# A change to a kernel

A Trainium2 kernel in raw Bass. Each change is traced through the code before it is run; then its result is given, and at the end why.

## The kernel

This version passes the check below.

~~~python
from contextlib import ExitStack
from itertools import combinations
import concourse.bass as bass
from concourse import mybir
F32 = mybir.dt.float32
F16 = mybir.dt.float16
F32R = mybir.dt.float32r
I32 = mybir.dt.int32
ALU = mybir.AluOpType
ACT = mybir.ActivationFunctionType
P = 128
QUAD = 32
PER_GRAM = P // QUAD
N_ONE_HOT = 9
PART_FROM = 3
WARM_UP = (20, 14)
TABLE_RING = 5
TABLE_K = 8
ACT_BLOCK = TABLE_K - 1
ONE_HOT_ROWS = 2048
def plan_tables(vocab):
    least = min(vocab)
    small = [f for f in range(len(vocab)) if vocab[f] == least and least % TABLE_K == 0 and least < ONE_HOT_ROWS]
    def runs_without(one_hot):
        runs = []
        for f in range(len(vocab)):
            if f in one_hot:
                continue
            if runs and runs[-1][-1] == f - 1 and len(runs[-1]) < 4:
                runs[-1].append(f)
            else:
                runs.append([f])
        return runs
    choices = [(*(f for f in fs if f != part), part) for fs in combinations(small, N_ONE_HOT) for part in fs]
    one_hot = min(choices, key=lambda fs: len(runs_without(fs)) + len(runs_without(fs[:-1])))
    return one_hot, runs_without(one_hot[:-1]), runs_without(one_hot)
def dlrm_tower_kernel(nc, bottom, ids, tables, w1, b1, w2, b2, w3, out):
    B, FEAT = ids.shape
    D = bottom.shape[1]
    N1, N2 = w1.shape[1], w2.shape[1]
    CHUNKS = B // P
    COLS = FEAT - 1
    TILES = -(-COLS // PER_GRAM)
    STAGED = TILES // 2
    LONG = COLS % PER_GRAM or PER_GRAM
    FIRST_TILE = [int(r >= LONG) for r in range(PER_GRAM)]
    FREE_ROW = STAGED * PER_GRAM + STAGED * PER_GRAM - LONG
    FREE = QUAD - FREE_ROW
    def place(f):
        t, r = divmod(f - 1, PER_GRAM)
        return r, FIRST_TILE[r] + t
    for f in range(1, FEAT):
        if place(f)[1] < STAGED:
            assert f <= FREE and f + STAGED * PER_GRAM <= FREE_ROW
    assert 2 * STAGED < TILES and COLS < QUAD
    GROUPS = P // PER_GRAM
    GSTEP = 128
    PER_UNIT = 8
    UNITS = GROUPS // PER_UNIT
    GRAM_ROWS = P - QUAD + COLS
    K1 = N1 // P
    PAIR_ROWS = FEAT * (FEAT - 1) // 2
    BANK = 512
    one_hot, *early_late = plan_tables([t.shape[0] for t in tables])
    runs = [early_late[c >= PART_FROM] for c in range(CHUNKS)]
    LAST = CHUNKS - 1
    *most, end_run = runs[LAST]
    runs[LAST] = [*most, end_run[:-1], end_run[-1:]]
    RUNS = [len(runs[c]) for c in range(CHUNKS)]
    LATE_RUNS = [2 * (c == LAST) for c in range(CHUNKS)]
    EARLY_RUNS = min(N_ONE_HOT - 1, RUNS[0])
    slot = {f: i for i, f in enumerate(f for run in runs[0] for f in run)}
    TBL_ROWS = tables[one_hot[0]].shape[0]
    TP = TBL_ROWS // TABLE_K
    TP16 = TP // 16 * 16
    BIAS_ROW = P - 1
    def chunks_of(n):
        return range(PART_FROM if n == N_ONE_HOT - 1 else 0, CHUNKS)
    def samples_of(n):
        return slice(chunks_of(n)[0] * P, B)
    pt_order = [("ids", 0), ("ids", 1)]
    for n in range(N_ONE_HOT):
        pt_order += [("ids", n + 2)] * (n + 2 < N_ONE_HOT) + [(0, n - 1)] * (0 < n <= EARLY_RUNS)
    pt_order += [(c, i) for c in range(CHUNKS) for i in range(RUNS[c]) if (c, i) >= (0, EARLY_RUNS)]
    with ExitStack() as ctx:
        def sb(name, shape, dt=F32):
            return ctx.enter_context(nc.sbuf_tensor(name, shape, dt))
        def ps(name, shape):
            return ctx.enter_context(nc.psum_tensor(name, shape, F32))
        def sem(name):
            return ctx.enter_context(nc.semaphore(name))
        ids_sb = sb("ids_sb", [P, CHUNKS * FEAT], I32)
        ids_h = sb("ids_h", [P, N_ONE_HOT, CHUNKS], F16)
        ids_b = sb("ids_b", [P, 2, B])
        row_i = sb("row_i", [P, TABLE_K], I32)
        row_f = sb("row_f", [P, TABLE_K])
        tbl = sb("tbl", [P, TABLE_RING, TABLE_K, D])
        high = sb("high", [P, 2, TABLE_K, D], F32R)
        low = sb("low", [P, 2, TABLE_K, D], F32R)
        hot = sb("hot", [P, 2, TABLE_K, B], F32R)
        away = sb("away", [P, B])
        rows = sb("rows", [P, 2, len(slot), D])
        ET = sb("ET", [P, CHUNKS, P, QUAD])
        Z = sb("Z", [P, 2, TILES, P])
        W1Z = sb("W1Z", [P, TILES - STAGED, N1])
        W1A = sb("W1A", [P, N1])
        W1B = sb("W1B", [P, N1])
        W1AB = sb("W1AB", [P, N1])
        W2S = sb("W2S", [P, K1, N2])
        W3S = sb("W3S", [P, N2])
        b2_sb = sb("b2_sb", [P, N2])
        ident = sb("ident", [P, P])
        ident_h = sb("ident_h", [P, P], F16)
        ones = sb("ones", [1, P])
        warm = sb("warm", [P, P], F16)
        bot = sb("bot", [P, CHUNKS, D])
        botT = sb("botT", [P, CHUNKS, P])
        H1T = sb("H1T", [P, K1, P])
        H2 = sb("H2", [P, N2])
        prod = sb("prod", [P, N2])
        y = sb("y", [P, CHUNKS])
        pT = [ps(f"pT{i}", [P, BANK]) for i in range(2)]
        pG = [ps(f"pG{i}", [P, PER_UNIT * GSTEP]) for i in range(2)]
        pH = ps("pH", [P, K1 * P])
        pF = ps("pF", [P, N2])
        spare_use = (LAST, RUNS[LAST] - 2)
        pH_last = pT[pt_order.index(spare_use) % 2]
        ids_in = sem("ids_in")
        tbl_in = [sem(f"tbl_in_{n}") for n in range(N_ONE_HOT)]
        bot_in = sem("bot_in")
        w1ab_in = sem("w1ab_in")
        weights_in = sem("weights_in")
        w1z_in = sem("w1z_in")
        rows_in = [[sem(f"rows_in_{c}_{i}") for i in range(RUNS[c])] for c in range(CHUNKS)]
        ident_zero = sem("ident_zero")
        ident_done = sem("ident_done")
        ident_h_done = sem("ident_h_done")
        row_i_done = sem("row_i_done")
        row_f_done = sem("row_f_done")
        ids_h_done = sem("ids_h_done")
        ids_spread = sem("ids_spread")
        ids_b_done = sem("ids_b_done")
        high_done = sem("high_done")
        low_done = sem("low_done")
        hot_done = sem("hot_done")
        away_done = sem("away_done")
        hot_act_done = sem("hot_act_done")
        looked_up = sem("looked_up")
        lookup_moved = sem("lookup_moved")
        pads_done = sem("pads_done")
        w1z_zeroed = sem("w1z_zeroed")
        w1ab_done = sem("w1ab_done")
        bot_transposed = sem("bot_transposed")
        bot_moved = sem("bot_moved")
        transposed = sem("transposed")
        et_act = sem("et_act")
        et_dve = sem("et_dve")
        grams = sem("grams")
        z_act = sem("z_act")
        z_dve = sem("z_dve")
        packed_long = sem("packed_long")
        packed_short = sem("packed_short")
        packed_pool = sem("packed_pool")
        warm_done = sem("warm_done")
        dense1 = sem("dense1")
        z_zeroed = sem("z_zeroed")
        ones_done = sem("ones_done")
        h1_done = sem("h1_done")
        dense2 = sem("dense2")
        h2_done = sem("h2_done")
        y_done = sem("y_done")
        out_done = sem("out_done")
        block = ctx.enter_context(nc.Block())
        def mover(i):
            return (et_dve, et_act)[i % 2]
        def moved_until(c, i):
            return sum(len(range(i % 2, RUNS[b], 2)) for b in range(c)) + i // 2 + 1
        def transposed_until(c, i):
            return sum(RUNS[:c]) + i + 1
        def pack(eng, c, r):
            return eng.dma_start(Z[QUAD * r + FREE_ROW:QUAD * (r + 1), c % 2, STAGED + FIRST_TILE[r]:2 * STAGED, :],
                                 Z[QUAD * r:QUAD * r + FREE, c % 2, FIRST_TILE[r]:STAGED, :])
        @block.sync
        def _(sp):
            sp.dma_start(ids_sb[:, :], ids.rearrange("(p c) f -> p (c f)", c=CHUNKS)).then_inc(ids_in, 16)
            for n, f in enumerate(one_hot):
                if n >= TABLE_RING:
                    sp.wait_ge(low_done, n - TABLE_RING + 1)
                t = tables[f].rearrange("(p k) d -> p k d", k=TABLE_K)
                sp.dma_start(tbl[0:TP16, n % TABLE_RING, :, :], t[0:TP16, :, :]).then_inc(tbl_in[n], 16)
                sp.dma_start(tbl[TP16:TP, n % TABLE_RING, :, :], t[TP16:TP, :, :]).then_inc(tbl_in[n], 16)
                if n == 1:
                    sp.dma_start(bot[:, :, :], bottom.rearrange("(p c) d -> p c d", c=CHUNKS)).then_inc(bot_in, 16)
            sp.dma_start(W1A[:, :], w1[0:D, :]).then_inc(w1ab_in, 16)
            sp.dma_start(W1B[:, :], w1[D + PAIR_ROWS:D + PAIR_ROWS + D, :]).then_inc(w1ab_in, 16)
            sp.wait_ge(w1z_zeroed, TILES - STAGED)
            for f in range(1, FEAT):
                r, t = place(f)
                to, row = (t, QUAD * r + FREE_ROW) if t < STAGED else (t - STAGED, QUAD * r)
                at = D + f * (f - 1) // 2
                sp.dma_start(W1Z[row:row + f, to, :], w1[at:at + f, :]).then_inc(w1z_in, 16)
            sp.dma_start(W1Z[BIAS_ROW:BIAS_ROW + 1, TILES - 1 - STAGED, :], b1.rearrange("(a n) -> a n", a=1)).then_inc(w1z_in, 16)
            sp.dma_start(b2_sb[:, :], b2.rearrange("(a n) -> a n", a=1).to_broadcast([P, N2])).then_inc(weights_in, 16)
            sp.dma_start(W2S[:, :, :], w2.rearrange("(k p) n -> p k n", p=P)).then_inc(weights_in, 16)
            sp.dma_start(W3S[:, :], w3.rearrange("n a -> a n").to_broadcast([P, N2])).then_inc(weights_in, 16)
            for c in range(CHUNKS):
                sp.wait_ge(z_dve, (c + 1) * UNITS)
                sp.wait_ge(z_act, (c + 1) * UNITS)
                for r in range(PER_GRAM - (c == LAST)):
                    pack(sp, c, r).then_inc(packed_long if r < LONG else packed_short, 16)
            sp.wait_ge(y_done, CHUNKS)
            sp.dma_start(out.rearrange("(p c) a -> p (c a)", c=CHUNKS), y[:, :]).then_inc(out_done, 16)
            sp.wait_ge(out_done, 16)
        @block.gpsimd
        def _(pool):
            pool.wait_ge(ident_zero, 1)
            pool.affine_select(out=ident[:, :], in_=ident[:, :], compare_op=ALU.not_equal, fill=1.0,
                               base=0, pattern=[[-1, P]], channel_multiplier=1).then_inc(ident_done, 1)
            pool.iota(row_i[:, :], pattern=[[1, TABLE_K]], base=0, channel_multiplier=TABLE_K).then_inc(row_i_done, 1)
            pool.wait_ge(ids_in, 16)
            for c in range(CHUNKS):
                for i, run in enumerate(runs[c]):
                    if c >= 2:
                        pool.wait_ge(transposed, transposed_until(c - 2, max(
                            j for j, before in enumerate(runs[c - 2]) if set(before) & set(run))))
                    for f in run:
                        pool.indirect_dma_start(
                            out=rows[:, c % 2, slot[f], :], out_offset=None, in_=tables[f][:, :],
                            in_offset=bass.IndirectOffsetOnAxis(ap=ids_sb[:, c * FEAT + f:c * FEAT + f + 1], axis=0),
                        ).then_inc(rows_in[c][i], 16)
            pool.wait_ge(z_dve, CHUNKS * UNITS)
            pool.wait_ge(z_act, CHUNKS * UNITS)
            pack(pool, LAST, PER_GRAM - 1).then_inc(packed_pool, 16)
        def move_run(engine_copy, eng, c, i):
            eng.wait_ge(transposed, transposed_until(c, i))
            f0, n = runs[c][i][0], len(runs[c][i])
            engine_copy(ET[:, c, :, f0:f0 + n].rearrange("d p f -> d f p"),
                        pT[pt_order.index((c, i)) % 2][:, 0:n * P].rearrange("d (f p) -> d f p", p=P)
                        ).then_inc(mover(i), 1)
        def move_gram(engine_copy, eng, c, u, half, moved):
            eng.wait_ge(grams, c * UNITS + u + 1)
            if c >= 2 and u == 0:
                eng.wait_ge(dense1, c - 1)
            src = pG[(c * UNITS + u) % 2][:, :].rearrange("m (j n) -> m j n", n=GSTEP)
            at = u * PER_UNIT * PER_GRAM
            for s in (2 * half, 2 * half + 1):
                for r in range(PER_GRAM):
                    n = len(range(r, COLS, PER_GRAM))
                    last = engine_copy(
                        Z[QUAD * r:QUAD * r + COLS, c % 2, FIRST_TILE[r]:FIRST_TILE[r] + n, at + s:at + PER_UNIT * PER_GRAM:PER_GRAM],
                        src[QUAD * s:QUAD * s + COLS, :, COLS * s + r:COLS * s + COLS:PER_GRAM].rearrange("m j t -> m t j"))
            last.then_inc(moved, 1)
        @block.scalar
        def _(act):
            def ids_and_high(n):
                act.wait_ge(ids_spread, n + 1)
                if n >= 2:
                    act.wait_ge(hot_done, (n - 1) * ACT_BLOCK)
                nc.scalar.copy(ids_b[:, n % 2, samples_of(n)],
                               pT[pt_order.index(("ids", n)) % 2][:, samples_of(n)]).then_inc(ids_b_done, 1)
                act.wait_ge(tbl_in[n], 32)
                if n >= 2:
                    act.wait_ge(looked_up, n - 1)
                nc.scalar.copy(high[0:TP, n % 2, :, :], tbl[0:TP, n % TABLE_RING, :, :]).then_inc(high_done, 1)
            def one_hot_block(n):
                act.wait_ge(ids_b_done, n + 1)
                if n:
                    act.wait_ge(hot_act_done, n)
                else:
                    act.wait_ge(row_f_done, 1)
                nc.scalar.activation(away[0:TP, samples_of(n)], ids_b[0:TP, n % 2, samples_of(n)], ACT.Abs, scale=-1.0,
                                     bias=row_f[0:TP, ACT_BLOCK:ACT_BLOCK + 1]).then_inc(away_done, 1)
                act.wait_ge(away_done, n + 1)
                if n >= 2:
                    act.wait_ge(looked_up, n - 1)
                nc.scalar.activation(hot[0:TP, n % 2, ACT_BLOCK, samples_of(n)], away[0:TP, samples_of(n)],
                                     ACT.Relu, scale=-1.0, bias=1.0).then_inc(hot_act_done, 1)
            def move_lookup(n):
                act.wait_ge(looked_up, n + 1)
                nc.scalar.copy(ET[:, chunks_of(n)[0]:CHUNKS, :, one_hot[n]].rearrange("d c p -> d (c p)"),
                               pG[n % 2][:, samples_of(n)]).then_inc(lookup_moved, 1)
            def zero_pads(c):
                nc.scalar.memzero(ET[:, c, :, FEAT:QUAD]).then_inc(pads_done, 1)
            ids_and_high(0)
            one_hot_block(0)
            for n in range(N_ONE_HOT):
                if n + 1 < N_ONE_HOT:
                    ids_and_high(n + 1)
                    one_hot_block(n + 1)
                if n:
                    move_lookup(n - 1)
                if n >= 2 and (n - 2) % 2 == 1 and n - 2 < EARLY_RUNS:
                    move_run(nc.scalar.copy, act, 0, n - 2)
                for t in range(2 * n, min(2 * n + 2, TILES - STAGED)):
                    nc.scalar.memzero(W1Z[:, t, :]).then_inc(w1z_zeroed, 1)
                if n == 3:
                    zero_pads(0)
            move_lookup(N_ONE_HOT - 1)
            def relu_h1(c):
                act.wait_ge(dense1, c + 1)
                half = K1 // 2
                for k in (0, half):
                    src = pH[:, k * P:(k + half) * P]
                    if c == LAST and k == half:
                        act.wait_ge(dense1, c + 2)
                        src = pH_last[:, 0:half * P]
                    nc.scalar.activation(H1T[:, k:k + half, :].rearrange("n k p -> n (k p)"),
                                         src, ACT.Relu).then_inc(h1_done, 1)
            def runs_of(c, first, end):
                for i in range(first, end):
                    if i % 2 == 1:
                        move_run(nc.scalar.copy, act, c, i)
            runs_of(0, max(N_ONE_HOT - 2, 0), RUNS[0])
            for c in range(CHUNKS):
                if c == 0:
                    act.wait_ge(z_zeroed, 1)
                    act.wait_ge(ones_done, 1)
                for u in range(UNITS):
                    move_gram(nc.scalar.copy, act, c, u, 1, z_act)
                if c + 1 < CHUNKS:
                    zero_pads(c + 1)
                before = RUNS[c + 1] - LATE_RUNS[c + 1] if c < LAST else 0
                runs_of(c + 1, 0, before)
                relu_h1(c)
                if c < LAST:
                    runs_of(c + 1, before, RUNS[c + 1])
        @block.vector
        def _(dve):
            nc.vector.memset(ident[:, :], 0.0).then_inc(ident_zero, 1)
            nc.vector.memset(warm[:, :], 0.0).then_inc(warm_done, 1)
            nc.vector.memset(Z[:, :, :, :], 0.0).then_inc(z_zeroed, 1)
            dve.wait_ge(ident_done, 1)
            nc.vector.tensor_copy(ident_h[:, :], ident[:, :]).then_inc(ident_h_done, 1)
            dve.wait_ge(row_i_done, 1)
            nc.vector.tensor_copy(row_f[:, :], row_i[:, :]).then_inc(row_f_done, 1)
            dve.wait_ge(ids_in, 16)
            ids_cf = ids_sb[:, :].rearrange("p (c f) -> p c f", f=FEAT)
            for n, f in enumerate(one_hot):
                nc.vector.tensor_copy(ids_h[:, n, :], ids_cf[:, :, f]).then_inc(ids_h_done, 1)
            dve.wait_ge(z_zeroed, 1)
            nc.vector.memset(Z[P - QUAD:P, :, TILES - 1, :], 1.0).then_inc(ones_done, 1)
            nc.vector.memset(ones[:, :], 1.0).then_inc(ones_done, 1)
            dve.wait_ge(row_f_done, 1)
            for n in range(N_ONE_HOT):
                dve.wait_ge(ids_b_done, n + 1)
                if n >= 2:
                    dve.wait_ge(looked_up, n - 1)
                for k in range(ACT_BLOCK):
                    if k == TABLE_K // 2:
                        dve.wait_ge(high_done, n + 1)
                        nc.vector.tensor_tensor(low[0:TP, n % 2, :, :], tbl[0:TP, n % TABLE_RING, :, :],
                                                high[0:TP, n % 2, :, :], ALU.subtract).then_inc(low_done, 1)
                    nc.vector.tensor_scalar(hot[0:TP, n % 2, k, samples_of(n)], ids_b[0:TP, n % 2, samples_of(n)],
                                            row_f[0:TP, k:k + 1], None, ALU.is_equal).then_inc(hot_done, 1)
                if n >= 2 and (n - 2) % 2 == 0 and n - 2 < EARLY_RUNS:
                    move_run(nc.vector.tensor_copy, dve, 0, n - 2)
            def dense3(c):
                dve.wait_ge(dense2, c + 1)
                if c == 0:
                    dve.wait_ge(weights_in, 3 * 16)
                if c:
                    dve.wait_ge(y_done, c)
                h2 = pF
                if c < LAST:
                    nc.vector.tensor_tensor(H2[:, :], pF[:, :], b2_sb[:, :], ALU.add).then_inc(h2_done, 1)
                    dve.wait_ge(h2_done, c + 1)
                    h2 = H2
                nc.vector.scalar_tensor_tensor(out=prod[:, :], in0=h2[:, :], scalar=0.0, in1=W3S[:, :],
                                               op0=ALU.max, op1=ALU.mult, accum_out=y[:, c:c + 1]).then_inc(y_done, 1)
            def runs_of(c, first, end):
                for i in range(first, end):
                    if i % 2 == 0:
                        move_run(nc.vector.tensor_copy, dve, c, i)
            runs_of(0, max(N_ONE_HOT - 2, 0), RUNS[0])
            dve.wait_ge(bot_transposed, 1)
            nc.vector.tensor_copy(botT[:, :, :].rearrange("d c p -> d (c p)"), pH[:, :]).then_inc(bot_moved, 1)
            dve.wait_ge(w1ab_in, 32)
            nc.vector.tensor_tensor(W1AB[:, :], W1A[:, :], W1B[:, :], ALU.add).then_inc(w1ab_done, 1)
            for c in range(CHUNKS):
                for u in range(UNITS):
                    move_gram(nc.vector.tensor_copy, dve, c, u, 0, z_dve)
                if c:
                    dense3(c - 1)
                if c + 1 < CHUNKS:
                    runs_of(c + 1, 0, RUNS[c + 1])
            dense3(CHUNKS - 1)
        @block.tensor
        def _(pe):
            def free_pt(use):
                k = pt_order.index(use)
                if k >= 2:
                    before = pt_order[k - 2]
                    if before[0] == "ids":
                        pe.wait_ge(ids_b_done, before[1] + 1)
                    else:
                        pe.wait_ge(mover(before[1]), moved_until(*before))
                return pT[k % 2]
            def spread_ids(n):
                pe.wait_ge(ids_h_done, n + 1)
                bank = free_pt(("ids", n))
                for c in chunks_of(n):
                    last = nc.tensor.matmul(bank[:, c * P:(c + 1) * P], ids_h[:, n, c:c + 1].to_broadcast([P, P]),
                                            ident_h[:, :], start=True, stop=True)
                last.then_inc(ids_spread, 1)
            def transpose_run(c, i):
                pe.wait_ge(rows_in[c][i], 16 * len(runs[c][i]))
                bank = free_pt((c, i))
                for x, f in enumerate(runs[c][i]):
                    last = nc.tensor.transpose(bank[:, x * P:(x + 1) * P], rows[:, c % 2, slot[f], :], ident[:, :])
                last.then_inc(transposed, 1)
            def dense_layer2(c):
                if 0 < c < LAST:
                    pe.wait_ge(h2_done, c)
                for k in range(K1):
                    if k % (K1 // 2) == 0:
                        pe.wait_ge(h1_done, 2 * c + k // (K1 // 2) + 1)
                    last = nc.tensor.matmul(pF[:, :], H1T[:, k, :], W2S[:, k, :],
                                            start=k == 0 and c < LAST, stop=k == K1 - 1)
                last.then_inc(dense2, 1)
            pe.wait_ge(warm_done, 1)
            for x in range(sum(WARM_UP)):
                if x == WARM_UP[0]:
                    pe.wait_ge(ident_h_done, 1)
                    spread_ids(0)
                    spread_ids(1)
                nc.tensor.matmul(pF[:, 0:P], warm[:, :], warm[:, :], start=True, stop=True)
            for n in range(N_ONE_HOT):
                if n == 1:
                    pe.wait_ge(bot_in, 16)
                    for c in range(CHUNKS):
                        last = nc.tensor.transpose(pH[:, c * P:(c + 1) * P], bot[:, c, :], ident[:, :])
                    last.then_inc(bot_transposed, 1)
                if n >= 2:
                    pe.wait_ge(lookup_moved, n - 1)
                half = TABLE_K // 2
                first, second = range(half), range(half, TABLE_K)
                for x, (part, blocks) in enumerate(((high, first), (low, first), (high, second), (low, second))):
                    if x < 2:
                        pe.wait_ge((high_done, low_done)[x], n + 1)
                    for k in blocks:
                        if part is high and k < ACT_BLOCK:
                            pe.wait_ge(hot_done, n * ACT_BLOCK + k + 1)
                        elif part is high:
                            pe.wait_ge(hot_act_done, n + 1)
                        last = nc.tensor.matmul(pG[n % 2][:, samples_of(n)], part[0:TP, n % 2, k, :],
                                                hot[0:TP, n % 2, k, samples_of(n)],
                                                start=x == 0 and k == 0, stop=x == 3 and k == TABLE_K - 1)
                last.then_inc(looked_up, 1)
                if n + 2 < N_ONE_HOT:
                    spread_ids(n + 2)
                if 0 < n <= EARLY_RUNS:
                    transpose_run(0, n - 1)
            for i in range(EARLY_RUNS, RUNS[0]):
                transpose_run(0, i)
            def dense_layer1(c, weights, acts, units=range(K1), first=False, last=False):
                for k in units:
                    bank, at, clears = pH, k, k == 0
                    if c == LAST and k >= K1 // 2:
                        bank, at, clears = pH_last, k - K1 // 2, k == K1 // 2
                    done = nc.tensor.matmul(bank[:, at * P:(at + 1) * P], weights[:, k * P:(k + 1) * P], acts,
                                            start=first and clears, stop=last, skip_group_check=True)
                return done
            def dense_layer1_bottom(c, units=range(K1)):
                if c:
                    pe.wait_ge(h1_done, 2 * c)
                else:
                    pe.wait_ge(bot_moved, 1)
                    pe.wait_ge(w1ab_done, 1)
                if c == LAST and K1 - 1 in units:
                    pe.wait_ge(mover(spare_use[1]), moved_until(*spare_use))
                dense_layer1(c, W1AB, botT[:, c, :], units, first=True)
            for c in range(CHUNKS):
                if c == CHUNKS - 1:
                    dense_layer1_bottom(c, range(K1 // 2))
                pe.wait_ge(pads_done, c + 1)
                for i in range(max(RUNS[c] - 2, 0), RUNS[c]):
                    pe.wait_ge(mover(i), moved_until(c, i))
                for u in range(UNITS):
                    k = c * UNITS + u
                    if k < 2 and c < PART_FROM:
                        pe.wait_ge(lookup_moved, N_ONE_HOT - (k % 2 != (N_ONE_HOT - 1) % 2))
                    elif k == 0:
                        pe.wait_ge(lookup_moved, N_ONE_HOT)
                    if k >= 2:
                        pe.wait_ge(z_dve, k - 1)
                        pe.wait_ge(z_act, k - 1)
                    for j in range(PER_UNIT):
                        s0 = PER_GRAM * (u * PER_UNIT + j)
                        four = ET[:, c, s0:s0 + PER_GRAM, :]
                        last = nc.tensor.matmul(pG[k % 2][0:GRAM_ROWS, j * GSTEP:j * GSTEP + PER_GRAM * COLS],
                                                four.rearrange("d s f -> d (s f)")[:, 0:GRAM_ROWS], four[:, :, 1:FEAT],
                                                start=True, stop=True)
                    last.then_inc(grams, 1)
                early = list(range(RUNS[c + 1] - LATE_RUNS[c + 1])) if c < LAST else []
                def next_run():
                    if early:
                        transpose_run(c + 1, early.pop(0))
                next_run()
                if c:
                    dense_layer2(c - 1)
                if c + 1 < LAST:
                    next_run()
                dense_layer1_bottom(c, range(K1 // 2, K1) if c == LAST else range(K1))
                next_run()
                if c == 0:
                    pe.wait_ge(weights_in, 3 * 16)
                    pe.wait_ge(ones_done, 1)
                    pe.wait_ge(w1z_in, 16 * (COLS + 1))
                pe.wait_ge(z_dve, (c + 1) * UNITS)
                pe.wait_ge(z_act, (c + 1) * UNITS)
                def pairs(t, units=range(K1), last=False):
                    return dense_layer1(c, W1Z[:, t - STAGED, :], Z[:, c % 2, t, :], units, last=last)
                for t in range(2 * STAGED, TILES):
                    pairs(t)
                    next_run()
                if c == 0:
                    next_run()
                if c == LAST:
                    pe.wait_ge(ones_done, 2)
                    pe.wait_ge(h2_done, c)
                    nc.tensor.matmul(pF[:, :], ones[0:1, :], b2_sb[0:1, :], start=True, stop=False)
                pe.wait_ge(packed_long, 16 * LONG * (c + 1))
                pairs(STAGED)
                next_run()
                pe.wait_ge(packed_short, 16 * ((PER_GRAM - LONG) * (c + 1) - (c == LAST)))
                if c == LAST:
                    pe.wait_ge(packed_pool, 16)
                end_tiles = range(STAGED + 1, 2 * STAGED)
                for units in ((range(K1 // 2), range(K1 // 2, K1)) if c == LAST else (range(K1),)):
                    for t in end_tiles:
                        done = pairs(t, units, last=t == end_tiles[-1])
                        if t != end_tiles[-1]:
                            next_run()
                    done.then_inc(dense1, 1)
                if c < LAST:
                    for i in range(RUNS[c + 1] - LATE_RUNS[c + 1], RUNS[c + 1]):
                        transpose_run(c + 1, i)
            dense_layer2(LAST)
def kernel(**inputs):
    import numpy as np
    import concourse.bacc as bacc
    from concourse.bass_utils import run_bass_kernel_spmd
    n_tables = sum(name.startswith("tbl_") for name in inputs)
    names = ["r_bottom_mlp_out", "ids"] + [f"tbl_{i}" for i in range(n_tables)] + ["W_top1", "b_top1", "W_top2", "b_top2", "W_top3"]
    nc = bacc.Bacc("TRN2", target_bir_lowering=False, num_devices=1)
    arrays, aps = {}, {}
    for name in names:
        a = np.ascontiguousarray(inputs[name])
        arrays[f"in_{name}"] = a
        aps[name] = nc.dram_tensor(f"in_{name}", a.shape, mybir.dt.from_np(a.dtype), kind="ExternalInput").ap()
    out = nc.dram_tensor("out_y", (inputs["ids"].shape[0], 1), F32, kind="ExternalOutput").ap()
    dlrm_tower_kernel(nc, aps["r_bottom_mlp_out"], aps["ids"], [aps[f"tbl_{i}"] for i in range(n_tables)],
                      aps["W_top1"], aps["b_top1"], aps["W_top2"], aps["b_top2"], aps["W_top3"], out)
    r = run_bass_kernel_spmd(nc, [arrays], core_ids=[0])
    return r.results[0]["out_y"]
~~~

## The check

Each version is built for the chip and then run in the instruction-level simulator with its race detector on. The run must end, and the outputs must be finite and agree with the reference within bounds. A version can fail by a data race, a semaphore race, a deadlock, NaN or inf, wrong values, a read of memory that it has not written, or a refusal by the build. The simulator fills memory that was never written with NaN and refuses most reads of bytes that still belong to an earlier tile.

## Change 1, to the kernel above

~~~diff
--- before.py
+++ after.py
@@ -12,7 +12,7 @@
 QUAD = 32
 PER_GRAM = P // QUAD
 N_ONE_HOT = 9
-PART_FROM = 3
+PART_FROM = 2
 WARM_UP = (20, 14)
 TABLE_RING = 5
 TABLE_K = 8
@@ -68,7 +68,8 @@
     runs[LAST] = [*most, end_run[:-1], end_run[-1:]]
     RUNS = [len(runs[c]) for c in range(CHUNKS)]
     LATE_RUNS = [2 * (c == LAST) for c in range(CHUNKS)]
-    EARLY_RUNS = min(N_ONE_HOT - 1, RUNS[0])
+    EARLY_RUNS = min(N_ONE_HOT - 2, RUNS[0])
+    DVE_LATER = max(N_ONE_HOT - 5, 0)
     slot = {f: i for i, f in enumerate(f for run in runs[0] for f in run)}
     TBL_ROWS = tables[one_hot[0]].shape[0]
     TP = TBL_ROWS // TABLE_K
@@ -79,7 +80,7 @@
     def samples_of(n):
         return slice(chunks_of(n)[0] * P, B)
     pt_order = [("ids", 0), ("ids", 1)]
-    for n in range(N_ONE_HOT):
+    for n in range(N_ONE_HOT - 1):
         pt_order += [("ids", n + 2)] * (n + 2 < N_ONE_HOT) + [(0, n - 1)] * (0 < n <= EARLY_RUNS)
     pt_order += [(c, i) for c in range(CHUNKS) for i in range(RUNS[c]) if (c, i) >= (0, EARLY_RUNS)]
     with ExitStack() as ctx:
@@ -122,7 +123,9 @@
         pT = [ps(f"pT{i}", [P, BANK]) for i in range(2)]
         pG = [ps(f"pG{i}", [P, PER_UNIT * GSTEP]) for i in range(2)]
         pH = ps("pH", [P, K1 * P])
-        pF = ps("pF", [P, N2])
+        pF = ps("pF", [P, BANK])
+        h2_psum = pF[:, 0:N2]
+        looked_up_psum = [pG[n % 2] for n in range(N_ONE_HOT - 1)] + [pF]
         spare_use = (LAST, RUNS[LAST] - 2)
         pH_last = pT[pt_order.index(spare_use) % 2]
         ids_in = sem("ids_in")
@@ -206,7 +209,7 @@
             for c in range(CHUNKS):
                 sp.wait_ge(z_dve, (c + 1) * UNITS)
                 sp.wait_ge(z_act, (c + 1) * UNITS)
-                for r in range(PER_GRAM - (c == LAST)):
+                for r in [r for r in range(PER_GRAM) if (c, r) != (LAST, LONG - 1)]:
                     pack(sp, c, r).then_inc(packed_long if r < LONG else packed_short, 16)
             sp.wait_ge(y_done, CHUNKS)
             sp.dma_start(out.rearrange("(p c) a -> p (c a)", c=CHUNKS), y[:, :]).then_inc(out_done, 16)
@@ -230,7 +233,7 @@
                         ).then_inc(rows_in[c][i], 16)
             pool.wait_ge(z_dve, CHUNKS * UNITS)
             pool.wait_ge(z_act, CHUNKS * UNITS)
-            pack(pool, LAST, PER_GRAM - 1).then_inc(packed_pool, 16)
+            pack(pool, LAST, LONG - 1).then_inc(packed_pool, 16)
         def move_run(engine_copy, eng, c, i):
             eng.wait_ge(transposed, transposed_until(c, i))
             f0, n = runs[c][i][0], len(runs[c][i])
@@ -247,7 +250,8 @@
                 for r in range(PER_GRAM):
                     n = len(range(r, COLS, PER_GRAM))
                     last = engine_copy(
-                        Z[QUAD * r:QUAD * r + COLS, c % 2, FIRST_TILE[r]:FIRST_TILE[r] + n, at + s:at + PER_UNIT * PER_GRAM:PER_GRAM],
+                        Z[QUAD * r:QUAD * r + COLS, c % 2, FIRST_TILE[r]:FIRST_TILE[r] + n,
+                          at + s:at + PER_UNIT * PER_GRAM:PER_GRAM],
                         src[QUAD * s:QUAD * s + COLS, :, COLS * s + r:COLS * s + COLS:PER_GRAM].rearrange("m j t -> m t j"))
             last.then_inc(moved, 1)
         @block.scalar
@@ -278,7 +282,7 @@
             def move_lookup(n):
                 act.wait_ge(looked_up, n + 1)
                 nc.scalar.copy(ET[:, chunks_of(n)[0]:CHUNKS, :, one_hot[n]].rearrange("d c p -> d (c p)"),
-                               pG[n % 2][:, samples_of(n)]).then_inc(lookup_moved, 1)
+                               looked_up_psum[n][:, samples_of(n)]).then_inc(lookup_moved, 1)
             def zero_pads(c):
                 nc.scalar.memzero(ET[:, c, :, FEAT:QUAD]).then_inc(pads_done, 1)
             ids_and_high(0)
@@ -295,7 +299,6 @@
                     nc.scalar.memzero(W1Z[:, t, :]).then_inc(w1z_zeroed, 1)
                 if n == 3:
                     zero_pads(0)
-            move_lookup(N_ONE_HOT - 1)
             def relu_h1(c):
                 act.wait_ge(dense1, c + 1)
                 half = K1 // 2
@@ -310,7 +313,7 @@
                 for i in range(first, end):
                     if i % 2 == 1:
                         move_run(nc.scalar.copy, act, c, i)
-            runs_of(0, max(N_ONE_HOT - 2, 0), RUNS[0])
+            runs_of(0, N_ONE_HOT - 2, RUNS[0])
             for c in range(CHUNKS):
                 if c == 0:
                     act.wait_ge(z_zeroed, 1)
@@ -321,6 +324,8 @@
                     zero_pads(c + 1)
                 before = RUNS[c + 1] - LATE_RUNS[c + 1] if c < LAST else 0
                 runs_of(c + 1, 0, before)
+                if c == 0:
+                    move_lookup(N_ONE_HOT - 1)
                 relu_h1(c)
                 if c < LAST:
                     runs_of(c + 1, before, RUNS[c + 1])
@@ -341,7 +346,7 @@
             nc.vector.memset(Z[P - QUAD:P, :, TILES - 1, :], 1.0).then_inc(ones_done, 1)
             nc.vector.memset(ones[:, :], 1.0).then_inc(ones_done, 1)
             dve.wait_ge(row_f_done, 1)
-            for n in range(N_ONE_HOT):
+            def one_hot_and_low(n):
                 dve.wait_ge(ids_b_done, n + 1)
                 if n >= 2:
                     dve.wait_ge(looked_up, n - 1)
@@ -352,7 +357,9 @@
                                                 high[0:TP, n % 2, :, :], ALU.subtract).then_inc(low_done, 1)
                     nc.vector.tensor_scalar(hot[0:TP, n % 2, k, samples_of(n)], ids_b[0:TP, n % 2, samples_of(n)],
                                             row_f[0:TP, k:k + 1], None, ALU.is_equal).then_inc(hot_done, 1)
-                if n >= 2 and (n - 2) % 2 == 0 and n - 2 < EARLY_RUNS:
+            for n in range(N_ONE_HOT - 1):
+                one_hot_and_low(n)
+                if n >= 2 and (n - 2) % 2 == 0 and n - 2 < min(EARLY_RUNS, DVE_LATER):
                     move_run(nc.vector.tensor_copy, dve, 0, n - 2)
             def dense3(c):
                 dve.wait_ge(dense2, c + 1)
@@ -360,22 +367,23 @@
                     dve.wait_ge(weights_in, 3 * 16)
                 if c:
                     dve.wait_ge(y_done, c)
-                h2 = pF
+                h2 = h2_psum
                 if c < LAST:
-                    nc.vector.tensor_tensor(H2[:, :], pF[:, :], b2_sb[:, :], ALU.add).then_inc(h2_done, 1)
+                    nc.vector.tensor_tensor(H2[:, :], h2_psum, b2_sb[:, :], ALU.add).then_inc(h2_done, 1)
                     dve.wait_ge(h2_done, c + 1)
-                    h2 = H2
-                nc.vector.scalar_tensor_tensor(out=prod[:, :], in0=h2[:, :], scalar=0.0, in1=W3S[:, :],
+                    h2 = H2[:, :]
+                nc.vector.scalar_tensor_tensor(out=prod[:, :], in0=h2, scalar=0.0, in1=W3S[:, :],
                                                op0=ALU.max, op1=ALU.mult, accum_out=y[:, c:c + 1]).then_inc(y_done, 1)
             def runs_of(c, first, end):
                 for i in range(first, end):
                     if i % 2 == 0:
                         move_run(nc.vector.tensor_copy, dve, c, i)
-            runs_of(0, max(N_ONE_HOT - 2, 0), RUNS[0])
+            runs_of(0, DVE_LATER, RUNS[0])
             dve.wait_ge(bot_transposed, 1)
             nc.vector.tensor_copy(botT[:, :, :].rearrange("d c p -> d (c p)"), pH[:, :]).then_inc(bot_moved, 1)
             dve.wait_ge(w1ab_in, 32)
             nc.vector.tensor_tensor(W1AB[:, :], W1A[:, :], W1B[:, :], ALU.add).then_inc(w1ab_done, 1)
+            one_hot_and_low(N_ONE_HOT - 1)
             for c in range(CHUNKS):
                 for u in range(UNITS):
                     move_gram(nc.vector.tensor_copy, dve, c, u, 0, z_dve)
@@ -409,12 +417,14 @@
                     last = nc.tensor.transpose(bank[:, x * P:(x + 1) * P], rows[:, c % 2, slot[f], :], ident[:, :])
                 last.then_inc(transposed, 1)
             def dense_layer2(c):
-                if 0 < c < LAST:
+                if c == 0:
+                    pe.wait_ge(lookup_moved, N_ONE_HOT)
+                elif c < LAST:
                     pe.wait_ge(h2_done, c)
                 for k in range(K1):
                     if k % (K1 // 2) == 0:
                         pe.wait_ge(h1_done, 2 * c + k // (K1 // 2) + 1)
-                    last = nc.tensor.matmul(pF[:, :], H1T[:, k, :], W2S[:, k, :],
+                    last = nc.tensor.matmul(h2_psum, H1T[:, k, :], W2S[:, k, :],
                                             start=k == 0 and c < LAST, stop=k == K1 - 1)
                 last.then_inc(dense2, 1)
             pe.wait_ge(warm_done, 1)
@@ -424,14 +434,7 @@
                     spread_ids(0)
                     spread_ids(1)
                 nc.tensor.matmul(pF[:, 0:P], warm[:, :], warm[:, :], start=True, stop=True)
-            for n in range(N_ONE_HOT):
-                if n == 1:
-                    pe.wait_ge(bot_in, 16)
-                    for c in range(CHUNKS):
-                        last = nc.tensor.transpose(pH[:, c * P:(c + 1) * P], bot[:, c, :], ident[:, :])
-                    last.then_inc(bot_transposed, 1)
-                if n >= 2:
-                    pe.wait_ge(lookup_moved, n - 1)
+            def look_up(n):
                 half = TABLE_K // 2
                 first, second = range(half), range(half, TABLE_K)
                 for x, (part, blocks) in enumerate(((high, first), (low, first), (high, second), (low, second))):
@@ -442,10 +445,19 @@
                             pe.wait_ge(hot_done, n * ACT_BLOCK + k + 1)
                         elif part is high:
                             pe.wait_ge(hot_act_done, n + 1)
-                        last = nc.tensor.matmul(pG[n % 2][:, samples_of(n)], part[0:TP, n % 2, k, :],
+                        last = nc.tensor.matmul(looked_up_psum[n][:, samples_of(n)], part[0:TP, n % 2, k, :],
                                                 hot[0:TP, n % 2, k, samples_of(n)],
                                                 start=x == 0 and k == 0, stop=x == 3 and k == TABLE_K - 1)
                 last.then_inc(looked_up, 1)
+            for n in range(N_ONE_HOT - 1):
+                if n == 1:
+                    pe.wait_ge(bot_in, 16)
+                    for c in range(CHUNKS):
+                        last = nc.tensor.transpose(pH[:, c * P:(c + 1) * P], bot[:, c, :], ident[:, :])
+                    last.then_inc(bot_transposed, 1)
+                if n >= 2:
+                    pe.wait_ge(lookup_moved, n - 1)
+                look_up(n)
                 if n + 2 < N_ONE_HOT:
                     spread_ids(n + 2)
                 if 0 < n <= EARLY_RUNS:
@@ -477,10 +489,8 @@
                     pe.wait_ge(mover(i), moved_until(c, i))
                 for u in range(UNITS):
                     k = c * UNITS + u
-                    if k < 2 and c < PART_FROM:
-                        pe.wait_ge(lookup_moved, N_ONE_HOT - (k % 2 != (N_ONE_HOT - 1) % 2))
-                    elif k == 0:
-                        pe.wait_ge(lookup_moved, N_ONE_HOT)
+                    if k == 0:
+                        pe.wait_ge(lookup_moved, N_ONE_HOT - 1)
                     if k >= 2:
                         pe.wait_ge(z_dve, k - 1)
                         pe.wait_ge(z_act, k - 1)
@@ -515,16 +525,17 @@
                     next_run()
                 if c == 0:
                     next_run()
+                    look_up(N_ONE_HOT - 1)
                 if c == LAST:
                     pe.wait_ge(ones_done, 2)
                     pe.wait_ge(h2_done, c)
-                    nc.tensor.matmul(pF[:, :], ones[0:1, :], b2_sb[0:1, :], start=True, stop=False)
-                pe.wait_ge(packed_long, 16 * LONG * (c + 1))
+                    nc.tensor.matmul(h2_psum, ones[0:1, :], b2_sb[0:1, :], start=True, stop=False)
+                pe.wait_ge(packed_long, 16 * (LONG * (c + 1) - (c == LAST)))
+                if c == LAST:
+                    pe.wait_ge(packed_pool, 16)
                 pairs(STAGED)
                 next_run()
-                pe.wait_ge(packed_short, 16 * ((PER_GRAM - LONG) * (c + 1) - (c == LAST)))
-                if c == LAST:
-                    pe.wait_ge(packed_pool, 16)
+                pe.wait_ge(packed_short, 16 * (PER_GRAM - LONG) * (c + 1))
                 end_tiles = range(STAGED + 1, 2 * STAGED)
                 for units in ((range(K1 // 2), range(K1 // 2, K1)) if c == LAST else (range(K1),)):
                     for t in end_tiles:
~~~

### Trace

**Step 1. Hunks in order.**
- `PART_FROM` 3→2: the ninth lookup covers chunks 2 and 3. Touches `runs`, `samples_of(8)`, `ids_b`, `hot`, `away`, `ET`.
- `EARLY_RUNS` cap 8→7; `DVE_LATER = 4`; `pt_order` loop is `range(8)`.
- `pF` grows to `[P, BANK]`; new `h2_psum`; `looked_up_psum[8]` is `pF`.
- The pack that Pool does for the last chunk becomes r = LONG-1; `packed_long`, `packed_short` and `packed_pool` waits change.
- The `Z` slice is only rewrapped.
- ACT: `move_lookup(8)` goes from before the gram loop to chunk 0, between `runs_of(1, ...)` and `relu_h1(0)`.
- DVE: the lookup body becomes `one_hot_and_low(n)`; n=8 runs after `W1AB`; moves of runs 4 and up leave the loop.
- `dense3` takes access patterns in place of tensors.
- PE: `look_up(n)`; n=8 is issued in chunk 0 after the unstaged pair tile; `dense_layer2(0)` waits `lookup_moved` 9; the gram waits shrink to `lookup_moved` 8 at k=0.

**Step 2. Shapes.** The `botT` copy from `pH` makes CHUNKS equal K1. Shapes are not printed, so the working numbers are CHUNKS=4, B=512, FEAT=27, giving COLS=26, TILES=7, STAGED=3, LONG=2, FIRST_TILE=[0,0,1,1], FREE_ROW=22, FREE=10, UNITS=4.

**Step 3. PSUM space.** `pT` takes 2×2048 bytes, `pG` 2×4096, `pH` 2048, `pF` now 2048. That is 4096+8192+2048+2048 = 16384 bytes, exactly the 16 KiB per partition the Trainium skill's PSUM page gives. Each tensor starts on a bank boundary, so columns 256:512 of `pF` stay in one bank.

**Step 4. Do all runs still get transposed?** Chunk 2 now uses the late list. Calls of `next_run` during c=0: after the grams, for c+1<LAST, after the bottom, after tile 6, the c==0 one, after tile 3, after tile 4, so 7. During c=1 there are 6, during c=2 there are 5. The passing code had RUNS[3]-2 = late-1 runs to place in c=2, so late ≤ 6; it had early in c=1, so early ≤ 6. Now RUNS[2]=late ≤ 6 against 6 calls. All are issued.

**Step 5. `pt_order` against PE issue order.** Since RUNS[0] ≤ 6, EARLY_RUNS is RUNS[0]. List: ids0, ids1, ids2, ids3, (0,0), ids4, (0,1), ids5, (0,2), ids6, (0,3), ids7, (0,4), ids8, (0,5), then chunk 1. PE issues `spread_ids(n + 2)` then `transpose_run(0, n - 1)` for n=0..7: the same sequence. Bank parity agrees.

**Step 6. Does deferring run 4 on DVE lock the lookups?** DVE moves runs 0 and 2 in its loop (n=2, 4), and run 4 after n=7. At PE n=6, `transpose_run(0,5)` at index 14 waits index 12, (0,4), with `et_dve` ≥ 3. DVE first has to finish `one_hot_and_low(7)`: `ids_b_done` 8, `looked_up` 6, `high_done` 8. ACT gives these at its n=6, needing `ids_spread` 8 (PE n=5), `hot_done` 42 (DVE n=5) and `looked_up` 6 (PE n=5). None depends on PE passing the blocked transpose. DVE then waits `transposed` 5, issued at PE n=5. ACT at n=7 needs `ids_spread` 9, which PE issues at n=6 before the blocked transpose, and `hot_done` 49. Its `move_run(0,5)` then waits for that transpose. No cycle.
Movers stay complete: DVE 0, 2, then `runs_of(0, 4, ...)`; ACT 1, 3, 5, then from 7.

**Step 7. Inputs of the ninth lookup.** `ids_b` slot 0 is overwritten after `hot_done` 49, when table 6 is done. `high`, `low` and both writers of `hot` slot 0 wait `looked_up` 7, the end of look_up(6). `tbl` slot 3 was loaded after `low_done` 4. DVE reaches `one_hot_and_low(8)` after `bot_transposed` (PE n=1) and `w1ab_in` 32, which SP issues without needing `low_done` above 4. `samples_of(8)`=256:512 is the same for spread, copy, compare, activation and matmul, so no unwritten column is read. PE waits for `high_done` 9, `hot_done` up to 63, `low_done` 9 and `hot_act_done` 9 inside `look_up`.

**Step 8. First grams.** k=0 waits `lookup_moved` 8: `move_lookup(7)` occurs in ACT's loop at n=8, so both `pG` buffers are free and columns of tables 0..7 are in ET. Do chunks 0 and 1 lack the ninth table? `early_late[c >= PART_FROM]` gives them the early list, which gathers it. The mover waits cover it.

**Step 9. `pF` life.** Warm-up matmuls precede on PE. look_up(8) writes 256:512 with start on its first matmul. ACT reads after `looked_up` 9. The next PE write is `dense_layer2(0)`, called at c=1, after `pe.wait_ge(lookup_moved, N_ONE_HOT)`. Its start flag clears the bank's bits, so no stale sum survives. DVE reads `h2_psum` only after `dense2`. At LAST the bias matmul waits `h2_done` 3 and starts the group afresh. Could the bank collide between ACT's read and a PE write? The same wait excludes it.

**Step 10. Who orders ET chunk 2's ninth column?** Chunk 2 grams have no `lookup_moved` wait of their own (k=8). PE passed value 9 in `dense_layer2(0)` during c=1, earlier on its own stream. Chunk 3 follows too. Other writers touch other columns.

**Step 11. Can ACT's new position block?** At c=0 ACT does run moves 1, 3, 5 of chunk 1, then `move_lookup(8)`. If RUNS[1]=6, (1,5) is transposed after look_up(8): PE needs `packed_long`, pairs(3), that run's `rows_in` and the (1,3) mover, none behind `move_lookup(8)`. PE c=1 grams reach k=6 needing `z_act` 5, which follows `relu_h1(0)`; that needs `dense1` 1, issued at the end of PE c=0. No cycle.

**Step 12. Packs.** At the last chunk SP does r=0,2,3, Pool r=1. Totals: `packed_long` 7×16=112, wait 16·(8-1)=112; `packed_short` 8×16=128, wait 128; `packed_pool` 16. Tile 3 receives only the rows of r=0 and r=1, since r≥2 writes tiles 4:6, and `packed_pool` is now waited before `pairs(STAGED)`. Can different chunks' partial increments mix? Chunk c+1 packs need its z copies, whose grams PE issues after waiting for chunk c's packs. Closed.

**Step 13. Gather buffers.** Pool for c=2 waits for the latest chunk 0 run sharing a table with `run`; late tables are a subset of early, so `max` has an element and every slot is covered.

**Step 14. Operands.** `dense3` passes `h2_psum` or `H2[:, :]`, each two-dimensional; one PSUM input per instruction. Matmul moving width 256 is within 512.

**Step 15. Weighing.** No fault was found. The riskiest new access is the lookup in `pF`, shared with layer 2 and feeding chunk 2's ET column; `pe.wait_ge(lookup_moved, N_ONE_HOT)` in `dense_layer2(0)` closes both. The forecast is a pass, with remaining doubt on the shapes not printed.

Verdict before the run: it passes the check (chance of passing: 90 in 100).

### Result

The version passed the check.

## Why change 1 passed

A near version deadlocked:

~~~text
DeadlockException: Deadlock detected!
simulate(): machine quiescent with 33 timeline(s) still parked — deadlock:
  core 0 I-116: parked on SemWait { wait: SyncWait { sync_type: semaphore, id: 164, ant_name: Some("z_dve"), wait_mode: sem_ge_imm, wait_value: Some(8), wait_reg: None }, receive_overhead_ns: 0 }
  core 0 I-1420: parked on SemWait { wait: SyncWait { sync_type: semaphore, id: 160, ant_name: Some("et_act"), wait_mode: sem_ge_imm, wait_value: Some(4), wait_reg: None }, receive_overhead_ns: 29 }
[cut]
~~~

From that version to this one:

~~~diff
--- before.py
+++ after.py
@@ -321,10 +321,10 @@
                 for u in range(UNITS):
                     move_gram(nc.scalar.copy, act, c, u, 1, z_act)
-                if c == 0:
-                    move_lookup(N_ONE_HOT - 1)
                 if c + 1 < CHUNKS:
                     zero_pads(c + 1)
                 before = RUNS[c + 1] - LATE_RUNS[c + 1] if c < LAST else 0
                 runs_of(c + 1, 0, before)
+                if c == 0:
+                    move_lookup(N_ONE_HOT - 1)
                 relu_h1(c)
                 if c < LAST:
~~~

The easiest place to break was ACT's `move_lookup(N_ONE_HOT - 1)` in chunk 0. It waits for `looked_up` 9, and PE issues that lookup only after several `next_run()` calls.

Taking FEAT=27 (not printed), five such calls precede `look_up(N_ONE_HOT - 1)`, for runs (1,0) to (1,4). `free_pt` for (1,3) waits until (1,1) has left the same bank, an ACT move counted by `et_act`. This version issues `runs_of(c + 1, 0, before)` ahead of `move_lookup`, so ACT makes that move first. Run (1,5) comes after the lookup, but nothing PE needs to reach it stands behind `move_lookup`.

The near version put `move_lookup` ahead of those moves. ACT waited for the lookup, and PE waited before it for ACT's move of (1,1). The message fits: `et_act` at 4 is `moved_until(1, 1)` when chunk 0 has three odd runs, likely PE's wait. `z_dve` at 8 is likely SP's wait for chunk 1 (UNITS is 4), a consequence.

The deciding rule comes from the code: an engine stream passes a wait on another stream's count only when that stream can supply the count without anything that stands behind the wait. The message shows the streams parked.

The trace in hindsight. The forecast was right, for the real cause. Step 11 decided it: it lists ACT's moves of runs 1, 3 and 5 before `move_lookup(8)` and finds nothing PE needs behind that copy. It tests (1,5) but does not spell out that (1,3) must have its bank freed before the lookup is issued, which is what the near version broke. Step 2's working shapes were assumed, since the shapes are not printed; the `et_act` value 4 agrees with six runs in chunk 0, though seven would give it too. The pass settles the doubt on shapes for this checker; a chip was not run.

To carry over. When a wait for another engine's late result is moved within a stream, list which buffer-freeing copies stand behind it and check that the producer needs none of them before it issues that result.
